# A change to a kernel

A Trainium2 kernel in Tile. Each change is traced through the code before it is run; then its result is given, and at the end why.

## The inputs

The reference program's inputs, by name, type and shape:

~~~text
x: float32 [16, 128, 128]
ctx_1024: float32 [16, 77, 128]
fside_BxSxS2_0: float32 [16, 128, 77]
mask_BxSxS2_ik1: int32 [16, 128, 77]
mask_BxS2_bf0: bool [16, 77]
mask_BxS2_bk0: bool [16, 77]
g_xattn: float32 [4]
g_ffn: float32 [4]
L0_xattn_wq_k: float32 [128, 128]
L0_xattn_wq_b: float32 [128]
L0_xattn_wk_k: float32 [128, 128]
L0_xattn_wk_b: float32 [128]
L0_xattn_wv_k: float32 [128, 128]
L0_xattn_wv_b: float32 [128]
L0_xattn_wo_k: float32 [128, 128]
L0_xattn_wo_b: float32 [128]
L0_ffn_gate_w: float32 [8, 128]
L0_ffn_w1: float32 [8, 128, 128]
L0_ffn_w2: float32 [8, 128, 128]
L1_xattn_Wq: float32 [128, 128]
L1_xattn_bq: float32 [128]
L1_xattn_Wk: float32 [128, 128]
L1_xattn_bk: float32 [128]
L1_xattn_Wv: float32 [128, 128]
L1_xattn_bv: float32 [128]
L1_xattn_Wo: float32 [128, 128]
L1_xattn_bo: float32 [128]
L1_ffn_router_w: float32 [8, 128]
L1_ffn_router_b: float32 [8]
L1_ffn_w1: float32 [8, 128, 512]
L1_ffn_b1: float32 [8, 512]
L1_ffn_w2: float32 [8, 512, 128]
L1_ffn_b2: float32 [8, 128]
L1_ffn_gamma: float32 [128]
L1_ffn_beta: float32 [128]
L2_xattn_Wq: float32 [128, 1024]
L2_xattn_bq: float32 [1024]
L2_xattn_Wk: float32 [128, 1024]
L2_xattn_bk: float32 [1024]
L2_xattn_Wv: float32 [128, 1024]
L2_xattn_bv: float32 [1024]
L2_xattn_Wo: float32 [1024, 128]
L2_xattn_bo: float32 [128]
L2_ffn_w1: float32 [512, 128]
L2_ffn_b1: float32 [512]
L2_ffn_w2: float32 [128, 512]
L2_ffn_b2: float32 [128]
L3_xattn_ln_g: float32 [128]
L3_xattn_ln_b: float32 [128]
L3_xattn_Wq: float32 [128, 512]
L3_xattn_Wkv: float32 [128, 1024]
L3_xattn_Wo: float32 [512, 128]
L3_ffn_Wr: float32 [128, 8]
L3_ffn_W1: float32 [8, 128, 512]
L3_ffn_b1: float32 [8, 512]
L3_ffn_W2: float32 [8, 512, 128]
L3_ffn_b2: float32 [8, 128]
~~~

## The kernel

This version passes the check below. Parts that the changes do not touch are left out, as marked.

~~~python
import math
from contextlib import ExitStack
import numpy as np
import concourse.bass as bass
import concourse.tile as tile
from concourse import mybir
from concourse.masks import make_identity
from concourse._compat import with_exitstack
F32 = mybir.dt.float32
F16 = mybir.dt.float16
BF16 = mybir.dt.bfloat16
F8 = mybir.dt.float8e4
# ... lines 13 to 16 left out
AX = mybir.AxisListType
PSUM = bass.MemoryType.PSUM
P = 128
B = 16
D = 128
SK = 77
NG = 4
GB = B // NG
GT = GB * P
GK = GB * SK
E = 8
# ... lines 28 to 40 left out
def kernel_body(ctx: ExitStack, tc: tile.TileContext, io):
    nc = tc.nc
    keep = ctx.enter_context(tc.tile_pool(name="keep", bufs=1))
    lnp = ctx.enter_context(tc.tile_pool(name="lnp", bufs=1))
    sm = ctx.enter_context(tc.tile_pool(name="sm", bufs=4))
    ps = ctx.enter_context(tc.tile_pool(name="ps", bufs=2, space=PSUM))
    def load(name, shape, src, dtype=F32, pool=keep, eng=None, **kw):
        t = pool.tile(shape, dtype, name=name, **kw)
        (eng or nc.sync).dma_start(out=t, in_=src)
        return t
    x = []
    for g in range(NG):
        x.append(load(f"x{g}", [P, GB, D], io["x"][g * GB:(g + 1) * GB].rearrange("b s d -> s b d")))
    cols = load("cols", [P, NCOL], io["cols"], eng=nc.scalar)
    w01 = load("w01", [P, 8, D], io["w01"], eng=nc.scalar)
    ctxT = load("ctxT", [P, B * SK], io["ctxT"], eng=nc.scalar)
    rows = load("rows", [P, NROW], io["rows"].partition_broadcast(P), eng=nc.scalar)
    ident = keep.tile([P, P], F32, name="ident")
    make_identity(nc, ident)
# ... lines 60 to 78 left out
    qb = keep.tile([P, 10], F32, name="qb")
    S8, S64 = 1.0 / math.sqrt(8.0), 0.125
    nc.vector.tensor_scalar(qb[:, 0:1], cols[:, C_BQ0:C_BQ0 + 1], S8, None, op0=ALU.mult)
    nc.vector.tensor_scalar(qb[:, 1:2], cols[:, C_BQ1:C_BQ1 + 1], S8, None, op0=ALU.mult)
    nc.vector.tensor_scalar(qb[:, 2:10], cols[:, C_BQ2:C_BQ2 + 8], S64, None, op0=ALU.mult)
    def gated_row(name, at, gate):
        t = keep.tile([P, D], F32, name=name)
        nc.vector.tensor_scalar(t, rows[:, at:at + D], tg[:, gate:gate + 1], None, op0=ALU.mult)
# ... lines 87 to 90 left out
    def rstd_of(var):
        v = sm.tile([P, GB], F32, name="ln_v")
        nc.vector.tensor_scalar(v, var, EPS, None, op0=ALU.add)
        lg = sm.tile([P, GB], F32, name="ln_lg")
        nc.scalar.activation(lg, v, AF.Ln)
        r0 = sm.tile([P, GB], F32, name="ln_r0")
        nc.scalar.activation(r0, lg, AF.Exp, scale=-0.5)
        t = sm.tile([P, GB], F32, name="ln_t")
        nc.vector.tensor_tensor(t, v, r0, ALU.mult)
        nc.vector.tensor_tensor(t, t, r0, ALU.mult)
        nc.vector.tensor_scalar(t, t, -0.5, 1.5, op0=ALU.mult, op1=ALU.add)
        r = sm.tile([P, GB], F32, name="ln_r")
        nc.vector.tensor_tensor(r, r0, t, ALU.mult)
        return r
    def norm_steps(out, src):
        mem = {}
        def stats():
            mem["mv"] = sm.tile([P, GB, 2], F32, name="ln_mv")
            st = sm.tile([P, GB, 6], F32, name="ln_st")
            for i in range(GB):
                nc.vector.bn_stats(st[:, i, :], src()[:, i, :])
                nc.vector.bn_aggr(mem["mv"][:, i, :], st[:, i, :])
        def rstd():
            mem["r"] = rstd_of(mem["mv"][:, :, 1])
        def scaled():
            o = out()
            for i in range(GB):
                nc.vector.tensor_scalar(o[:, i, :], src()[:, i, :], mem["mv"][:, i, 0:1], mem["r"][:, i:i + 1],
                                        op0=ALU.subtract, op1=ALU.mult)
        return [stats, rstd, scaled]
    def transposed(src, affine=False):
        tp = ps.tile([P, GB, P], F32, tag="M", name="tp")
        for i in range(GB):
            nc.tensor.transpose(tp[:, i, :], src[:, i, :], ident)
        out = lnp.tile([P, GT], F32, tag="xT", name="xT", bufs=4)
        flat = tp.rearrange("p a b -> p (a b)")
        if affine:
            nc.vector.tensor_scalar(out, flat, cols[:, C_LNG:C_LNG + 1], cols[:, C_LNB:C_LNB + 1],
                                    op0=ALU.mult, op1=ALU.add)
        else:
            nc.scalar.copy(out, flat)
        return out
    def layer_norm_steps(mem, g, twice=False):
        def fresh():
            mem["xn"] = lnp.tile([P, GB, D], F32, tag="xn", name="xn", bufs=3)
            return mem["xn"]
        steps = norm_steps(fresh, lambda: x[g])
        if twice:
            first = {}
            def keep_first():
                first["xn"] = mem["xn"]
            more = norm_steps(fresh, lambda: first["xn"])
            steps = steps + [lambda: (keep_first(), more[0]())] + more[1:]
        return steps
    def layer_norm(g):
        mem = {}
# ... lines 147 to 158 stand in the diff
        def run(self):
# ... lines 160 to 207 stand in the diff
            piece = (rest.reshape(1).view(np.uint32) & np.uint32(0xFFFF0000)).view(np.float32)[0]
            pieces.append(float(piece))
            rest = np.float32(rest - piece)
        digit = wk.tile([P, 1], F32, name=f"{name}d", bufs=1)
        nc.gpsimd.memset(digit, 0.0)
        for r in range(0, P, apart):
            nc.gpsimd.memset(digit[r:r + 3], pieces[0])
            for n in (1, 2):
                nc.gpsimd.affine_select(out=digit[r:r + 3], in_=digit[r:r + 3], pattern=[[0, 1]],
                                        compare_op=ALU.is_gt, fill=pieces[n], base=n, channel_multiplier=-1)
        t = wk.tile([P, B, SK], BF16, name=name, bufs=1)
        nc.gpsimd.tensor_scalar(t.rearrange("p b k -> p (b k)"), mask, sub, digit, op0=ALU.subtract, op1=ALU.mult)
        return t
    def add_key_penalty(S, j, rows_of, pen, b):
        nc.tensor.matmul(S[:, j, 0:4 * SK], lhsT=ones16[rows_of],
                         rhs=pen[rows_of, b, :].unsqueeze(1).to_broadcast([rows_of.stop - rows_of.start, 4, SK]),
                         start=True, stop=False)
    def gate_bias(layer, g):
        nc.gpsimd.tensor_tensor(x[g], x[g], gbo[layer].unsqueeze(1).to_broadcast([P, GB, D]), ALU.add)
# ... lines 227 to 233 stand in the diff
        keys = ctxT[:, g * GK:(g + 1) * GK]
        mem = {}
        def queries():
            xT = transposed(mem["xn"])
            gate_bias(layer, g)
            q_ps = ps.tile([P, GT], F32, tag="M", name="q_ps")
            nc.tensor.matmul(q_ps, lhsT=w01[:, w, :], rhs=xT, start=True, stop=True)
            mem["q"] = wk.tile([P, GT], F32, tag="qs", name="qs")
            nc.scalar.activation(mem["q"], q_ps, AF.Identity, bias=qb[:, layer:layer + 1], scale=S8)
# ... lines 243 to 249 stand in the diff
                                    headmask.unsqueeze(2).to_broadcast([P, 4, GK]), ALU.mult)
        def values(i):
            v_ps = ps.tile([P, D], F32, tag="M", name="v_ps")
            nc.tensor.matmul(v_ps[:SK], lhsT=keys[:, i * SK:(i + 1) * SK], rhs=w01[:, w + 2, :], start=True, stop=True)
# ... lines 254 to 281 stand in the diff
            mem["rT", i] = wk.tile([16, P], F32, tag="rT", name="rT")
            nc.scalar.copy(mem["rT", i], r_ps[:16])
        def sums_spread(i):
            r_ps = ps.tile([P, P], F32, tag="M", name="r_ps")
# ... lines 286 to 326 stand in the diff
        c0 = 4 * half
        keys = ctxT[:, g * GK:(g + 1) * GK]
        own = {}
        def queries(c):
            if c == 0:
                own["q"] = wk.tile([P, 4, GT], F32, tag="q", name="q")
            q_ps = ps.tile([P, GT], F32, tag="M", name="q_ps")
            nc.tensor.matmul(q_ps, lhsT=wq[:, (c0 + c) * P:(c0 + c + 1) * P], rhs=mem["xT"], start=True, stop=True)
            if has_bias:
                nc.scalar.activation(own["q"][:, c, :], q_ps, AF.Identity, bias=qb[:, 2 + c0 + c:3 + c0 + c], scale=S64)
            else:
                nc.scalar.activation(own["q"][:, c, :], q_ps, AF.Copy, scale=S64)
        def keys_of(c):
            if c == 0:
                own["k"] = wk.tile([P, 4, GK], F32, tag="k", name="k")
            k_ps = ps.tile([P, GK], F32, tag="M", name="k_ps")
            nc.tensor.matmul(k_ps, lhsT=wkv[:, (c0 + c) * P:(c0 + c + 1) * P], rhs=keys, start=True, stop=True)
            if has_bias:
                nc.vector.tensor_scalar(own["k"][:, c, :], k_ps, cols[:, C_BK2 + c0 + c:C_BK2 + c0 + c + 1], None, op0=ALU.add)
            else:
                nc.vector.tensor_copy(own["k"][:, c, :], k_ps)
        def values(i):
            v_ps = ps.tile([P, 512], F32, tag="M", name="v_ps")
            at = width + half * 512
            nc.tensor.matmul(v_ps[:SK], lhsT=keys[:, i * SK:(i + 1) * SK], rhs=wkv[:, at:at + 512], start=True, stop=True)
            own["v", i] = wk.tile([P, 512], F32, tag="v", name="v", bufs=4)
            if has_bias:
                nc.vector.tensor_tensor(own["v", i][:SK], v_ps[:SK], rows[:SK, R_BV2 + half * 512:R_BV2 + half * 512 + 512],
# ... lines 355 to 361 stand in the diff
                    add_key_penalty(S, a, at, penalty, g * GB + i)
            for c in range(4):
                for a, at in enumerate(halves):
# ... lines 365 to 377 stand in the diff
            y = ps.tile([P, D], F32, tag="M", name="y")
            for c in range(4):
# ... lines 380 to 392 stand in the diff
        ex = pool.tile([P, B, E], F32, name="r_ex")
        nc.vector.tensor_tensor(ex, lg, mx.unsqueeze(2).to_broadcast([P, B, E]), ALU.subtract)
        nc.scalar.activation(ex, ex, AF.Exp)
        sums = pool.tile([P, B], F32, name="r_sums")
        nc.vector.tensor_reduce(sums, ex, axis=AX.X, op=ALU.add)
        rs = pool.tile([P, B], F32, name="r_rs")
        nc.vector.reciprocal(rs, sums)
        pr = pool.tile([P, B, E], F32, name="r_pr")
        nc.vector.tensor_tensor(pr, ex, rs.unsqueeze(2).to_broadcast([P, B, E]), ALU.mult)
        return pr
    early = ExitStack()
    f0w = early.enter_context(tc.tile_pool(name="f0w", bufs=1))
    with tc.tile_pool(name="a0", bufs=2) as wk, tc.manual_schedule():
        m0 = load("m0", [P, B, SK], io["mask0"].rearrange("b q k -> q b k"), dtype=I32, pool=wk, bufs=1)
        gp = load("gp", [P, B, SK], io["fside"].rearrange("b q k -> q b k"), pool=wk, bufs=1)
        gw0 = load("gw0", [P, E], io["gw0"], pool=f0w)
        w1 = load("w1_0", [P, E, P], io["w1_0"], pool=f0w)
        w2 = load("w2_0", [P, E, P], io["w2_0"], pool=f0w)
        m1 = load("m1", [P, B * SK], io["mask1"].bitcast(U8).partition_broadcast(P), dtype=U8)
        m3 = load("m3", [P, B * SK], io["mask3"].bitcast(U8).partition_broadcast(P), dtype=U8)
        vxs = []
        for n in range(GB):
            vxs.append(wk.tile([P, 4, 160], F32, name=f"vx{n}", bufs=1))
# ... lines 416 to 425 stand in the diff
            t = f0.tile(shape, dtype, name=name)
            nc.gpsimd.memset(t, 1.0)
            for pattern, op, base, cm in selects:
                nc.gpsimd.affine_select(out=t, in_=t, pattern=pattern, compare_op=op, fill=0.0, base=base,
                                        channel_multiplier=cm)
            return t
        earlier = ones_and("earlier", [P, E, E], F32, ([[1, E], [-1, E]], ALU.is_gt, 0, 0))
        above = ones_and("above", [P, P], BF16, ([[1, P]], ALU.is_gt, 0, -1))
# ... lines 434 to 438 left out
        lane = f0.tile([P, 1], I32, name="lane")
        nc.gpsimd.iota(lane, pattern=[[0, 1]], base=0, channel_multiplier=1)
        lane16 = f0.tile([P, 1], I32, name="lane16")
        nc.vector.tensor_scalar(lane16, lane, 15, None, op0=ALU.bitwise_and)
# ... lines 443 to 445 left out
        lg = ps.tile([P, B, E], F32, tag="M", name="lg")
        for g in range(NG):
            _, xT = layer_norm(g)
            xTs.append(xT)
            for i in range(GB):
                nc.tensor.matmul(lg[:, g * GB + i, :], lhsT=xT[:, i * P:(i + 1) * P], rhs=gw0, start=True, stop=True)
        pr = softmax8(lg, f0)
        wide = [P, B, E, E]
        p_other = pr.unsqueeze(2).to_broadcast(wide)
        p_own = pr.unsqueeze(3).to_broadcast(wide)
        before = f0.tile(wide, F32, name="before")
        tie = f0.tile(wide, F32, name="tie")
        nc.vector.tensor_tensor(tie, p_other, p_own, ALU.is_equal)
        nc.vector.tensor_tensor(tie, tie, earlier.unsqueeze(1).to_broadcast(wide), ALU.mult)
# ... lines 460 to 462 left out
        nc.vector.tensor_reduce(rank, before, axis=AX.X, op=ALU.add)
        nc.vector.tensor_tensor(before, before, p_other, ALU.mult)
        mass = f0.tile([P, B, E], F32, name="mass")
        nc.vector.tensor_reduce(mass, before, axis=AX.X, op=ALU.add)
# ... lines 467 to 469 left out
        R = f0.tile([P, B, E], F32, name="R")
        nc.vector.tensor_tensor(R, pr, rank, ALU.subtract)
        nc.vector.tensor_tensor(R, R, chosen, ALU.mult)
        nc.vector.tensor_scalar(chosen, chosen, 1.0, 1e9, op0=ALU.subtract, op1=ALU.mult)
        nc.vector.tensor_tensor(R, R, chosen, ALU.add)
        RB = f0.tile([P, B, P], F32, name="RB")
        for g in range(NG):
            rx = f0.tile([P, GB, E, 16], F32, name="rx", bufs=2)
            nc.vector.tensor_copy(rx, R[:, g * GB:(g + 1) * GB, :].unsqueeze(3).to_broadcast([P, GB, E, 16]))
            T = ps.tile([P, GB, P], F32, tag="T", name="T")
            for i in range(GB):
                nc.tensor.transpose(T[:, i, :], rx[:, i].rearrange("p e j -> p (e j)"), ident)
            nc.vector.tensor_copy(RB[:, g * GB:(g + 1) * GB, :], T)
        low = f0.tile([P, 1], F32, name="low0")
        nc.vector.memset(low, -16.0)
        for level in range(RLEV):
            step = 16.0 ** -level
            cut = sm.tile([P, 1], F32, name="cut")
            nc.vector.scalar_tensor_tensor(cut, offs, step, low, op0=ALU.mult, op1=ALU.add)
            hit = f0.tile([P, B * P], F32, name="hit")
            cnt = sm.tile([P, 1], F32, name="cnt")
            nc.vector.tensor_scalar(hit, RB.rearrange("p b t -> p (b t)"), cut, 0.0, op0=ALU.is_ge, op1=ALU.add,
                                    accum_out=cnt)
            full = sm.tile([P, 1], F32, name="full")
            nc.vector.tensor_scalar(full, cnt, float(CAP), None, op0=ALU.is_ge)
            k_ps = ps.tile([P, 1], F32, tag="M", name="k_ps")
            nc.tensor.matmul(k_ps, lhsT=block.rearrange("p e j -> p (e j)"), rhs=full, start=True, stop=True)
            new = f0.tile([P, 1], F32, name=f"low{level + 1}")
            nc.vector.scalar_tensor_tensor(new, k_ps, step, low, op0=ALU.mult, op1=ALU.add)
            low = new
        cutd = f0.tile([P, E], F32, name="cutd")
        nc.vector.tensor_scalar(cutd, first, low, None, op0=ALU.mult)
        c_ps = ps.tile([P, E], F32, tag="M", name="c_ps")
# ... lines 503 to 506 left out
        at = f0.tile([P, B, E], BF16, name="at")
        cb = cuts.unsqueeze(1).to_broadcast([P, B, E])
        nc.vector.tensor_tensor(over, R, cb, ALU.is_gt)
        nc.vector.tensor_tensor(at, R, cb, ALU.is_equal)
        o_ps = ps.tile([P, B, E], F32, tag="M", name="o_ps")
# ... lines 512 to 514 left out
        nc.vector.tensor_reduce(room, o_ps.rearrange("p b e -> p e b"), axis=AX.X, op=ALU.add)
        nc.vector.tensor_scalar(room, room, -1.0, float(CAP), op0=ALU.mult, op1=ALU.add)
        n_ps = ps.tile([P, B * E], F32, tag="M", name="n_ps")
# ... lines 518 to 522 left out
        nc.vector.tensor_tensor(fits, n_ps.rearrange("p (b e) -> p b e", e=E),
                                room.unsqueeze(1).to_broadcast([P, B, E]), ALU.is_lt)
        nc.vector.tensor_tensor(fits, fits, at, ALU.mult)
        nc.vector.tensor_tensor(fits, fits, over, ALU.add)
        sc = f0.tile([P, B, E], F32, name="sc")
        nc.vector.tensor_tensor(sc, fits, pr, ALU.mult)
        nc.vector.tensor_scalar(sc, sc, tg[:, 4:5], None, op0=ALU.mult)
        hT = {}
        for g in range(NG):
            for e in range(E):
                h_ps = ps.tile([P, GT], F32, tag=("M", "T")[e % 2], name="h_ps")
                nc.tensor.matmul(h_ps, lhsT=w1[:, e, :], rhs=xTs[g], start=True, stop=True)
                hT[g, e] = f0.tile([P, GT], F32, name=f"h0_{g}_{e}")
                nc.scalar.activation(hT[g, e], h_ps, AF.Gelu)
        for g in range(NG):
            for i in range(GB):
                t = g * GB + i
                for e0 in range(0, E, 4):
                    y = ps.tile([P, 4, D], F32, tag=("M", "T")[e0 // 4], name="y")
# ... lines 542 to 544 left out
                    for e in range(4):
                        nc.vector.scalar_tensor_tensor(x[g][:, i, :], y[:, e, :], sc[:, t, e0 + e:e0 + e + 1],
                                                       x[g][:, i, :], op0=ALU.mult, op1=ALU.add)
    early.close()
    late = ctx.enter_context(tc.tile_pool(name="late", bufs=1))
    w1f1 = load("w1f1", [P, 4 * P], io["w1f1"], pool=late)
    w2f1 = load("w2f1", [P, 4, D], io["w2f1"].rearrange("(c p) d -> p c d", p=P), pool=late)
    wq2 = load("wq2", [P, 1024], io["wq2"], pool=late)
    wkv2 = load("wkv2", [P, 2048], io["wkv2"], pool=late)
    wo2 = load("wo2", [P, 8, D], io["wo2"].rearrange("(c p) d -> p c d", p=P), pool=late)
    w1f2 = load("w1f2", [P, 4 * P], io["w1f2"], pool=late)
    w2f2 = load("w2f2", [P, 4, D], io["w2f2"].rearrange("(c p) d -> p c d", p=P), pool=late)
    wq3 = load("wq3", [P, 512], io["wq3"], pool=late)
    wkv3 = load("wkv3", [P, 1024], io["wkv3"], pool=late)
    wo3 = load("wo3", [P, 4, D], io["wo3"].rearrange("(c p) d -> p c d", p=P), pool=late)
    wr3 = load("wr3", [P, E], io["wr3"], pool=late)
    b2f3 = load("b2f3", [E, D], io["b2f3"], pool=late)
    w3 = ctx.enter_context(tc.tile_pool(name="w3", bufs=2))
    def expert(e):
        a = load("w1f3", [P, 4 * P], io["w1f3"][e], pool=w3)
        b = load("w2f3", [P, 4, D], io["w2f3"][e].rearrange("(c p) d -> p c d", p=P), pool=w3)
        return a, b
    def first_expert_group(plan, tick, g, wk):
        mem = {}
        def shifted():
            mem["xT"] = transposed(mem["xn"])
            nc.gpsimd.tensor_tensor(mem["xn"], mem["xn"],
                                    rows[:, R_B2F1:R_B2F1 + D].unsqueeze(1).to_broadcast([P, GB, D]), ALU.add)
            mem["h"] = wk.tile([P, 4, GT], F32, tag="h", name="h", bufs=1)
        def hidden(c):
            h_ps = ps.tile([P, GT], F32, tag="M", name="h_ps")
            nc.tensor.matmul(h_ps, lhsT=w1f1[:, c * P:(c + 1) * P], rhs=mem["xT"], start=True, stop=True)
            b1 = cols[:, C_B1F1 + c:C_B1F1 + c + 1]
            if c % 2:
                nc.vector.tensor_scalar(mem["h"][:, c, :], h_ps, b1, 0.0, op0=ALU.add, op1=ALU.max)
            else:
                nc.scalar.activation(mem["h"][:, c, :], h_ps, AF.Relu, bias=b1)
        def out():
            y = ps.tile([P, GB, D], F32, tag="M", name="y")
            for i in range(GB):
                for c in range(4):
                    nc.tensor.matmul(y[:, i, :], lhsT=mem["h"][:, c, i * P:(i + 1) * P], rhs=w2f1[:, c, :],
                                     start=(c == 0), stop=(c == 3))
            mem["z"] = wk.tile([P, GB, D], F32, tag="z", name="z", bufs=1)
            nc.vector.tensor_tensor(mem["z"], y, mem["xn"], ALU.add)
        def added():
            zn = mem["z"]
# ... lines 592 to 604 stand in the diff
            mem["xT"] = transposed(mem["xn"])
            mem["h"] = wk.tile([P, 4, GT], F8, tag="hq", name="hq", bufs=1)
        def hidden(c):
            h_ps = ps.tile([P, GT], F32, tag="M", name="h_ps")
            nc.tensor.matmul(h_ps, lhsT=w1f2[:, c * P:(c + 1) * P], rhs=mem["xT"], start=True, stop=True)
            nc.vector.tensor_scalar(mem["h"][:, c, :], h_ps, cols[:, C_B1F2 + c:C_B1F2 + c + 1], 0.0,
                                    op0=ALU.add, op1=ALU.max, saturate=False)
        def out():
            y = ps.tile([P, GB, D], F32, tag="M", name="y")
            for i in range(GB):
                for c in range(4):
                    nc.tensor.matmul(y[:, i, :], lhsT=mem["h"][:, c, i * P:(i + 1) * P], rhs=w2q[:, c, :],
                                     start=(c == 0), stop=(c == 3))
# ... lines 618 to 628 stand in the diff
        def turned():
            mem["xT"] = transposed(mem["xn"], affine=twice)
# ... lines 631 to 642 stand in the diff
            vxs.append(wk.tile([P, 4, 160], F32, name=f"vx{n}", bufs=1))
            nc.gpsimd.memset(vxs[n], 0.0)
        w2q = wk.tile([P, 4, D], F8, name="w2q", bufs=1)
        nc.vector.tensor_copy(w2q, w2f2, saturate=False)
# ... lines 647 to 660 stand in the diff
        lg = ps.tile([P, B, E], F32, tag="M", name="lg")
        for g in range(NG):
            _, xT = layer_norm(g)
            xTs.append(xT)
            for i in range(GB):
                nc.tensor.matmul(lg[:, g * GB + i, :], lhsT=xT[:, i * P:(i + 1) * P], rhs=wr3, start=True, stop=True)
        pr = softmax8(lg, f3)
        pm = f3.tile([P, B], F32, name="pm")
        nc.vector.tensor_reduce(pm, pr, axis=AX.X, op=ALU.max)
        ei = f3.tile([P, E], I32, name="ei")
# ... lines 671 to 673 left out
        efb = ef.unsqueeze(1).to_broadcast([P, B, E])
        pmb = pm.unsqueeze(2).to_broadcast([P, B, E])
        ix = f3.tile([P, B, E], F32, name="ix")
        nc.vector.tensor_tensor(ix, pr, pmb, ALU.is_lt)
        nc.vector.tensor_scalar(ix, ix, float(E), None, op0=ALU.mult)
        nc.vector.tensor_tensor(ix, ix, efb, ALU.add)
        least = f3.tile([P, B], F32, name="least")
        nc.vector.tensor_reduce(least, ix, axis=AX.X, op=ALU.min)
        wt = f3.tile([P, B, E], F32, name="wt")
        nc.vector.tensor_tensor(wt, efb, least.unsqueeze(2).to_broadcast([P, B, E]), ALU.is_equal)
        nc.vector.tensor_tensor(wt, wt, pmb, ALU.mult)
        nc.vector.tensor_scalar(wt, wt, tg[:, 7:8], None, op0=ALU.mult)
        for g in range(NG):
            T = ps.tile([P, GB, P], F32, tag="T", name="T")
            for i in range(GB):
                nc.tensor.transpose(T[:E, i, :], wt[:, g * GB + i, :], ident)
            wT = wk.tile([P, GB, P], F32, name="wT")
            nc.scalar.copy(wT[:E], T[:E])
            y = ps.tile([P, 2, GB, D], F32, tag="S", name="y")[:, 0]
# ... lines 693 to 695 left out
        for e in range(E):
            we1, we2 = ahead.pop(0)
            if e + 2 < E:
                ahead.append(expert(e + 2))
            for g in range(NG):
                hT3 = wk.tile([P, 4, GT], F32, name="hT3")
                for c in range(4):
                    h_ps = ps.tile([P, GT], F32, tag=("M", "T")[c % 2], name="h_ps")
                    nc.tensor.matmul(h_ps, lhsT=we1[:, c * P:(c + 1) * P], rhs=xTs[g], start=True, stop=True)
                    nc.scalar.activation(hT3[:, c, :], h_ps, AF.Gelu,
                                         bias=cols[:, C_B1F3 + 4 * e + c:C_B1F3 + 4 * e + c + 1])
                y = ps.tile([P, 2, GB, D], F32, tag="S", name="y")[:, 0]
# ... lines 708 to 711 left out
                for i in range(GB):
                    t = g * GB + i
                    nc.vector.scalar_tensor_tensor(x[g][:, i, :], y[:, i, :], wt[:, t, e:e + 1], x[g][:, i, :],
                                                   op0=ALU.mult, op1=ALU.add)
                if e == E - 1:
                    nc.sync.dma_start(out=io["out"][g * GB:(g + 1) * GB].rearrange("b s d -> s b d"), in_=x[g])
def _laid_out(a):
# ... lines 719 to 721 left out
    def split(v):
        return v.reshape(-1, P).T
    cols = np.concatenate(
# ... lines 725 to 727 left out
        + [split(a["L3_ffn_b1"])], axis=1)
# ... lines 729 to 731 left out
    w01 = np.stack([a[n] for n in ("L0_xattn_wq_k", "L0_xattn_wk_k", "L0_xattn_wv_k", "L0_xattn_wo_k",
                                   "L1_xattn_Wq", "L1_xattn_Wk", "L1_xattn_Wv", "L1_xattn_Wo")], axis=1)
    return {
        "x": c(a["x"]),
        "ctxT": c(a["ctx_1024"].transpose(2, 0, 1).reshape(D, B * SK)),
# ... lines 737 to 741 left out
        "gw0": c(a["L0_ffn_gate_w"].T),
        "w1_0": c(a["L0_ffn_w1"].transpose(2, 0, 1)), "w2_0": c(a["L0_ffn_w2"].transpose(2, 0, 1)),
        "w1f1": c(a["L1_ffn_w1"][0]), "w2f1": c(a["L1_ffn_w2"][0]),
        "wq2": c(a["L2_xattn_Wq"]),
        "wkv2": c(np.concatenate([a["L2_xattn_Wk"], a["L2_xattn_Wv"]], axis=1)), "wo2": c(a["L2_xattn_Wo"]),
        "w1f2": c(a["L2_ffn_w1"].T), "w2f2": c(a["L2_ffn_w2"].T),
        "wq3": c(a["L3_xattn_Wq"]), "wkv3": c(a["L3_xattn_Wkv"]), "wo3": c(a["L3_xattn_Wo"]),
        "wr3": c(a["L3_ffn_Wr"]), "b2f3": c(a["L3_ffn_b2"]),
        "w1f3": c(a["L3_ffn_W1"]), "w2f3": c(a["L3_ffn_W2"]),
    }
def kernel(**inputs):
# ... lines 753 to 757 left out
    io = {n: nc.dram_tensor(f"in_{n}", a.shape, mybir.dt.from_np(a.dtype), kind="ExternalInput").ap()
          for n, a in arrays.items()}
    io["out"] = nc.dram_tensor("out_x", (B, P, D), F32, kind="ExternalOutput").ap()
    with tile.TileContext(nc) as tc:
        kernel_body(tc, io)
    r = run_bass_kernel_spmd(nc, [{f"in_{n}": a for n, a in arrays.items()}], core_ids=[0])
    return r.results[0]["out_x"]
~~~

## The check

Each version is built for the chip and then run in the instruction-level simulator with its race detector on. The run must end, and the outputs must be finite and agree with the reference within bounds. A version can fail by a data race, a semaphore race, a deadlock, NaN or inf, wrong values, a read of memory that it has not written, or a refusal by the build. The simulator fills memory that was never written with NaN and refuses most reads of bytes that still belong to an earlier tile. Tile gives a tile its slot at its first write; tiles of one tag take their slots in the order in which the code first writes them, while other ready work may be reordered; a deadlock over slots is found when the kernel is built. The race detector takes semaphore waits and drains, with what follows from them, as order. Queue order serves between TensorE's matmuls and transposes, except in the row-tile case below; on another engine it does not order a compute instruction's write after an earlier compute instruction's read, whatever the distance. It also counts as data races, when nothing orders them, two engines on one PSUM bank and 32-partition quadrant, reads included; two matmuls from different row tiles of one tiling mode into one bank and quadrant; and two Pool instructions in which different Q7 cores both read or both write the same 16 partitions, the cores being counted from each operand's start partition. A wait on an engine's compute instruction covers its earlier compute instructions. Most reads of SBUF or PSUM bytes last written under another tensor's name are refused, padding included.

## Change 1, to the kernel above

~~~diff
--- before.py
+++ after.py
@@ -147,12 +147,12 @@
         for step in layer_norm_steps(mem, g):
             step()
         return mem["xn"], transposed(mem["xn"])
-    SC, QP, OUT, KV, YP, MID, TR = range(7)
+    SLOTS = ("Sb", "qb", "Ts", "Eb", "Ob", "kb", "Ss", "vb", "Os", "ms", "yb", "Es", "mid", "Tb")
     class Plan:
         def __init__(self):
             self.steps = {}
         def add(self, tick, slot, fn, *args):
-            self.steps.setdefault((tick, slot), []).append((fn, args))
+            self.steps.setdefault((tick, SLOTS.index(slot)), []).append((fn, args))
         def spread(self, tick, slot, fns, each=1):
             for n, fn in enumerate(fns):
                 self.add(tick + n // each, slot, fn)
@@ -160,48 +160,24 @@
             for at in sorted(self.steps):
                 for fn, args in self.steps[at]:
                     fn(*args)
-    def unit(plan, tick, wk, scores, source, weights, out):
-        mem = {}
-        def soft():
-            S = ps.tile([P, 2, 512], F32, tag="S", name="S")
-            scores(S)
-            src, head = source(S)
-            nmx = sm.tile([P, 2, 4], F32, name="nmx")
-            nc.vector.tensor_reduce(nmx, src, axis=AX.X, op=ALU.max, negate=True)
-            mem["pr"] = wk.tile([P, 8, SK], F32, tag="pr", name="pr")
-            mem["s"] = sm.tile([P, 8], F32, name="s")
-            for h in range(8):
-                nc.scalar.activation(mem["pr"][:, h, :], head(h), AF.Exp, bias=nmx[:, h // 4, h % 4:h % 4 + 1],
-                                     accum_out=mem["s"][:, h:h + 1])
-        def weigh():
-            mem["pw"] = weights(mem["pr"], mem["s"])
-        def turn():
-            mem["pT"] = []
-            for j in range(2):
-                T = ps.tile([P, 4, P], F32, tag="T", name="T")
-                for h in range(4):
-                    nc.tensor.transpose(T[:SK, h, :], mem["pw"][:, j * 4 + h, :], ident)
-                pT = wk.tile([P, 4, P], F32, tag="pT", name="pT", bufs=5)
-                if j == 0:
-                    nc.scalar.copy(pT[:SK], T[:SK])
-                else:
-                    nc.vector.tensor_copy(pT[:SK], T[:SK])
-                mem["pT"].append(pT)
-        plan.add(tick, SC, soft)
-        plan.add(tick, MID, weigh)
-        plan.add(tick + 1, TR, turn)
-        plan.add(tick + 2, OUT, lambda: out(mem["pT"]))
-    def in_bank(S):
+    def less_max(wk, lane, S, bufs):
         S4 = S[:, :, 0:4 * SK].rearrange("p a (c k) -> p a c k", k=SK)
-        return S4, lambda h: S4[:, h // 4, h % 4, :]
-    def normalized_weights(wk):
-        def weights(pr, s):
-            rinv = sm.tile([P, 8], F32, name="rinv")
-            nc.vector.reciprocal(rinv, s)
-            pw = wk.tile([P, 8, SK], F32, tag="pw", name="pw")
-            nc.gpsimd.tensor_tensor(pw, pr, rinv.unsqueeze(2).to_broadcast([P, 8, SK]), ALU.mult)
-            return pw
-        return weights
+        mx = sm.tile([P, 2, 4], F32, name="mx")
+        nc.vector.tensor_reduce(mx, S4, axis=AX.X, op=ALU.max)
+        pr = wk.tile([P, 8, SK], F32, tag=f"pr{lane}", name="pr", bufs=bufs)
+        nc.vector.tensor_tensor(pr.rearrange("p (a c) k -> p a c k", a=2), S4,
+                                mx.unsqueeze(3).to_broadcast([P, 2, 4, SK]), ALU.subtract)
+        return pr
+    def turned_weights(wk, lane, pw):
+        pTs = []
+        for j in range(2):
+            T = ps.tile([P, 4, P], F32, tag="T", name="T")
+            for h in range(4):
+                nc.tensor.transpose(T[:SK, h, :], pw[:, j * 4 + h, :], ident)
+            pT = wk.tile([P, 4, P], F32, tag=f"pT{lane}", name="pT", bufs=6 if lane == "s" else 4)
+            nc.scalar.copy(pT[:SK], T[:SK])
+            pTs.append(pT)
+        return pTs
     def key_penalty(wk, name, mask, sub, value, apart):
         pieces, rest = [], np.float32(value)
         for _ in range(3):
@@ -227,7 +203,7 @@
     def gate(layer, g, i, y):
         nc.vector.scalar_tensor_tensor(x[g][:, i, :], y, tg[:, layer:layer + 1], x[g][:, i, :],
                                        op0=ALU.mult, op1=ALU.add)
-    def small_group(plan, tick, layer, g, wk, vxs, penalty, lead, group_prob=None):
+    def small_group(plan, tick, layer, g, wk, vxs, lead, pen, strips_pen=None, group_prob=None):
         w = 4 * layer
         bk = (C_BK0, C_BK1)[layer]
         bv = (R_BV0, R_BV1)[layer]
@@ -243,7 +219,7 @@
         def keys_of():
             k_ps = ps.tile([P, GK], F32, tag="M", name="k_ps")
             nc.tensor.matmul(k_ps, lhsT=w01[:, w + 1, :], rhs=keys, start=True, stop=True)
-            kT = wk.tile([P, GK], F32, tag="ks", name="ks")
+            kT = wk.tile([P, GK], F32, tag="ks", name="ks", bufs=1)
             nc.scalar.activation(kT, k_ps, AF.Identity, bias=cols[:, bk:bk + 1])
             mem["k"] = wk.tile([P, 4, GK], F32, tag="k", name="kx")
             nc.gpsimd.tensor_tensor(mem["k"], kT.unsqueeze(1).to_broadcast([P, 4, GK]),
@@ -254,28 +230,35 @@
             bias = rows[:SK, bv:bv + D].rearrange("p (r h d) -> p r h d", h=4, d=8)
             nc.vector.tensor_tensor(vxs[i][:SK].rearrange("p r (h c) -> p r h c", c=40)[:, :, :, 0:8],
                                     v_ps[:SK].rearrange("p (r h d) -> p r h d", h=4, d=8), bias, ALU.add)
-        def scores(i, half, S):
+        def scores(i, half):
+            b = g * GB + i
+            S = ps.tile([P, 2, 512], F32, tag="S", name="S")
             strips = [slice(32 * (2 * half + j), 32 * (2 * half + j) + 32) for j in range(2)]
-            if group_prob is None:
-                for j, r in enumerate(strips):
-                    add_key_penalty(S, j, r, penalty, g * GB + i)
+            for j, r in enumerate(strips):
+                if strips_pen is not None:
+                    add_key_penalty(S, j, r, strips_pen, b)
+                else:
+                    nc.tensor.matmul(S[:, j, 0:4 * SK], lhsT=ident, rhs=pen[:, b, :].unsqueeze(1).to_broadcast([P, 4, SK]),
+                                     start=True, stop=False)
             for j, r in enumerate(strips):
                 nc.tensor.matmul(S[:, j, 0:4 * SK], lhsT=mem["q"][r, i * P:(i + 1) * P],
-                                 rhs=mem["k"][r, :, i * SK:(i + 1) * SK], start=group_prob is not None, stop=True)
-        def masked(i, S):
-            S4, _ = in_bank(S)
-            L = wk.tile([P, 8, SK], F32, tag="L", name="L")
-            L4 = L.rearrange("p (a c) k -> p a c k", a=2)
-            pen = penalty[:, g * GB + i, :].unsqueeze(1).unsqueeze(1).to_broadcast([P, 2, 4, SK])
-            nc.vector.tensor_tensor(L4, S4, pen, ALU.add)
-            return L4, lambda h: L[:, h, :]
-        def weighted(i, half, pr, s):
+                                 rhs=mem["k"][r, :, i * SK:(i + 1) * SK], start=False, stop=True)
+            mem["pr", i, half] = less_max(wk, "s", S, 4)
+        def exps(i, half):
+            pr = mem["pr", i, half]
+            nc.scalar.activation(pr, pr, AF.Exp)
+            mem["ex", i, half] = pr
+            if group_prob is not None:
+                pw = wk.tile([P, 8, SK], F32, tag="pws", name="pw", bufs=3)
+                nc.gpsimd.tensor_tensor(pw, pr, group_prob[:, g * GB + i, :].unsqueeze(1).to_broadcast([P, 8, SK]), ALU.mult)
+                mem["pr", i, half] = pw
+        def sums(i, half):
             if half == 0:
+                mem["s", i] = sm.tile([P, 16], F32, name="ss")
+            nc.vector.tensor_reduce(mem["s", i][:, 8 * half:8 * half + 8], mem["ex", i, half], axis=AX.X, op=ALU.add)
+            if half == 1:
                 mem["rinv", i] = sm.tile([P, 16], F32, name="rinvs")
-            nc.vector.reciprocal(mem["rinv", i][:, 8 * half:8 * half + 8], s)
-            pw = wk.tile([P, 8, SK], F32, tag="pw", name="pw")
-            nc.gpsimd.tensor_tensor(pw, pr, group_prob[:, g * GB + i, :].unsqueeze(1).to_broadcast([P, 8, SK]), ALU.mult)
-            return pw
+                nc.vector.reciprocal(mem["rinv", i], mem["s", i])
         def sums_turned(i):
             r_ps = ps.tile([P, P], F32, tag="M", name="r_ps")
             nc.tensor.transpose(r_ps[:16], mem["rinv", i], ident)
@@ -286,41 +269,35 @@
             nc.tensor.matmul(r_ps, lhsT=byhead, rhs=mem["rT", i], start=True, stop=True)
             mem["R", i] = wk.tile([P, P], F32, tag="R", name="R")
             nc.scalar.copy(mem["R", i], r_ps)
-        def out(i, half, pT):
-            if half == 0:
-                mem["aT", i] = wk.tile([P, P], F32, tag="aTs", name="aTs", bufs=3)
+        def turn(i, half):
+            mem["pT", i, half] = turned_weights(wk, "s", mem["pr", i, half])
+        def out(i):
+            mem["aT", i] = wk.tile([P, P], F32, tag="aTs", name="aTs")
             O = ps.tile([P, P], F32, tag="M", name="O")
             for h in range(4):
-                for j in range(2):
-                    r = 2 * half + j
+                for r in range(4):
                     nc.tensor.matmul(O[32 * r:32 * r + 32, :], lhsT=vxs[i][:SK, r, 32 * h:32 * h + 32],
-                                     rhs=pT[j][:SK, h, :], start=(h == 0), stop=(h == 3))
-            own = slice(64 * half, 64 * half + 64)
-            nc.scalar.copy(mem["aT", i][own], O[own])
-            if half == 1 and group_prob is not None:
-                nc.gpsimd.tensor_tensor(mem["aT", i], mem["aT", i], mem["R", i], ALU.mult)
+                                     rhs=mem["pT", i, r // 2][r % 2][:SK, h, :], start=(h == 0), stop=(h == 3))
+            nc.vector.tensor_tensor(mem["aT", i], O, mem["R", i], ALU.mult)
         def project(i):
             y = ps.tile([P, D], F32, tag="M", name="y")
             nc.tensor.matmul(y, lhsT=mem["aT", i], rhs=w01[:, w + 3, :], start=True, stop=True)
             gate(layer, g, i, y)
-        plan.spread(tick - lead, MID, layer_norm_steps(mem, g))
-        plan.add(tick - lead + 3, QP, queries)
-        plan.add(tick - lead + 2, KV, keys_of)
+        plan.spread(tick - lead, "mid", layer_norm_steps(mem, g))
+        plan.add(tick - lead + 3, "qb", queries)
+        plan.add(tick - lead + 2, "kb", keys_of)
         for i in range(GB):
+            t = tick + 2 * i
             for half in range(2):
-                t = tick + 2 * i + half
-                if group_prob is None:
-                    unit(plan, t, wk, lambda S, i=i, half=half: scores(i, half, S), in_bank,
-                         normalized_weights(wk), lambda pT, i=i, half=half: out(i, half, pT))
-                else:
-                    unit(plan, t, wk, lambda S, i=i, half=half: scores(i, half, S), lambda S, i=i: masked(i, S),
-                         lambda pr, s, i=i, half=half: weighted(i, half, pr, s),
-                         lambda pT, i=i, half=half: out(i, half, pT))
-            plan.add(tick + 2 * i, KV, values, i)
-            if group_prob is not None:
-                plan.add(tick + 2 * i + 2, KV, sums_turned, i)
-                plan.add(tick + 2 * i + 3, QP, sums_spread, i)
-            plan.add(tick + 2 * i + 4, YP, project, i)
+                plan.add(t + half, "Ss", scores, i, half)
+                plan.add(t + half, "Es", exps, i, half)
+                plan.add(t + half + 1, "kb", sums, i, half)
+                plan.add(t + half + 2, "Ts", turn, i, half)
+            plan.add(t + 2, "ms", values, i)
+            plan.add(t + 2, "ms", sums_turned, i)
+            plan.add(t + 3, "ms", sums_spread, i)
+            plan.add(t + 4, "Os", out, i)
+            plan.add(t + 5, "ms", project, i)
     def big_pass(plan, tick, layer, g, half, mem, wk, wq, wkv, wo, penalty):
         has_bias = layer == 2
         width = 1024 if layer == 2 else 512
@@ -355,7 +332,8 @@
                                         ALU.add)
             else:
                 nc.vector.tensor_copy(own["v", i][:SK], v_ps[:SK])
-        def scores(i, S):
+        def scores(i):
+            S = ps.tile([P, 2, 512], F32, tag="S", name="S")
             halves = [slice(0, 64), slice(64, 128)]
             if penalty is not None:
                 for a, at in enumerate(halves):
@@ -365,13 +343,25 @@
                     nc.tensor.matmul(S[:, a, c * SK:(c + 1) * SK], lhsT=own["q"][at, c, i * P:(i + 1) * P],
                                      rhs=own["k"][at, c, i * SK:(i + 1) * SK], start=penalty is None,
                                      stop=penalty is None or c == 3)
-        def out(i, pT):
+            own["pr", i] = less_max(wk, "b", S, 2)
+        def exps(i):
+            nc.scalar.activation(own["pr", i], own["pr", i], AF.Exp)
+        def weigh(i):
+            s = sm.tile([P, 8], F32, name="sb")
+            nc.vector.tensor_reduce(s, own["pr", i], axis=AX.X, op=ALU.add)
+            rinv = sm.tile([P, 8], F32, name="rinv")
+            nc.vector.reciprocal(rinv, s)
+            own["pw", i] = wk.tile([P, 8, SK], F32, tag="pwb", name="pw")
+            nc.gpsimd.tensor_tensor(own["pw", i], own["pr", i], rinv.unsqueeze(2).to_broadcast([P, 8, SK]), ALU.mult)
+        def turn(i):
+            own["pT", i] = turned_weights(wk, "b", own["pw", i])
+        def out(i):
             O = ps.tile([P, 4, P], F32, tag="M", name="O")
             for c in range(4):
                 for a in range(2):
                     h = 2 * c + a
                     nc.tensor.matmul(O[64 * a:64 * a + 64, c, :], lhsT=own["v", i][:SK, h * 64:(h + 1) * 64],
-                                     rhs=pT[a][:SK, c, :], start=True, stop=True)
+                                     rhs=own["pT", i][a][:SK, c, :], start=True, stop=True)
             own["aT", i] = wk.tile([P, 4, P], F32, tag="aT", name="aT")
             nc.scalar.copy(own["aT", i], O)
         def project(i):
@@ -380,13 +370,16 @@
                 nc.tensor.matmul(y, lhsT=own["aT", i][:, c, :], rhs=wo[:, c0 + c, :], start=(c == 0), stop=(c == 3))
             gate(layer, g, i, y)
         for c in range(4):
-            plan.add(tick - 4 + c, QP, queries, c)
-            plan.add(tick - 4 + c, KV, keys_of, c)
+            plan.add(tick - 4 + c, "qb", queries, c)
+            plan.add(tick - 4 + c, "kb", keys_of, c)
         for i in range(GB):
-            unit(plan, tick + i, wk, lambda S, i=i: scores(i, S), in_bank, normalized_weights(wk),
-                 lambda pT, i=i: out(i, pT))
-            plan.add(tick + i, KV, values, i)
-            plan.add(tick + i + 3, YP, project, i)
+            plan.add(tick + i, "Sb", scores, i)
+            plan.add(tick + i, "Eb", exps, i)
+            plan.add(tick + i, "mid", weigh, i)
+            plan.add(tick + i + 1, "Tb", turn, i)
+            plan.add(tick + i, "vb", values, i)
+            plan.add(tick + i + 2, "Ob", out, i)
+            plan.add(tick + i + 3, "yb", project, i)
     def softmax8(lg, pool):
         mx = pool.tile([P, B], F32, name="r_mx")
         nc.vector.tensor_reduce(mx, lg, axis=AX.X, op=ALU.max)
@@ -416,10 +409,11 @@
             nc.gpsimd.memset(vxs[n], 0.0)
         pen0 = wk.tile([P, B, SK], F32, name="pen0", bufs=1)
         nc.gpsimd.tensor_scalar(pen0, m0, 1.0, 1e9, op0=ALU.subtract, op1=ALU.mult)
+        tc.no_sync_barrier()
         nc.scalar.preload_act_table_set(LN_EXP)
         plan = Plan()
         for g in range(NG):
-            small_group(plan, 8 + 8 * g, 0, g, wk, vxs, pen0, 7, group_prob=gp)
+            small_group(plan, 8 + 8 * g, 0, g, wk, vxs, 7, pen0, group_prob=gp)
         plan.run()
     with tc.tile_pool(name="f0", bufs=1) as f0:
         def ones_and(name, shape, dtype, *selects):
@@ -592,13 +586,13 @@
             nc.gpsimd.tensor_tensor(zn, zn, ggamma.unsqueeze(1).to_broadcast([P, GB, D]), ALU.mult)
             nc.gpsimd.tensor_tensor(x[g], x[g], gbeta.unsqueeze(1).to_broadcast([P, GB, D]), ALU.add)
             nc.gpsimd.tensor_tensor(x[g], x[g], zn, ALU.add)
-        plan.spread(tick - 3, MID, layer_norm_steps(mem, g))
-        plan.add(tick, QP, shifted)
+        plan.spread(tick - 3, "mid", layer_norm_steps(mem, g))
+        plan.add(tick, "qb", shifted)
         for c in range(4):
-            plan.add(tick + 1, (QP, QP, KV, KV)[c], hidden, c)
-        plan.add(tick + 2, YP, out)
-        plan.spread(tick + 2, MID, norm_steps(lambda: mem["z"], lambda: mem["z"]))
-        plan.add(tick + 4, MID, added)
+            plan.add(tick + 1, ("qb", "kb", "vb", "vb")[c], hidden, c)
+        plan.add(tick + 2, "yb", out)
+        plan.spread(tick + 2, "mid", norm_steps(lambda: mem["z"], lambda: mem["z"]))
+        plan.add(tick + 4, "mid", added)
     def quantized_group(plan, tick, g, wk):
         mem = {}
         def turned():
@@ -618,11 +612,11 @@
             yq = wk.tile([P, GB, D], F16, tag="yq", name="yq", bufs=1)
             nc.vector.tensor_tensor(yq, y, b2q.unsqueeze(1).to_broadcast([P, GB, D]), ALU.add)
             nc.vector.scalar_tensor_tensor(x[g], yq, tg[:, 6:7], x[g], op0=ALU.mult, op1=ALU.add)
-        plan.spread(tick - 2, MID, layer_norm_steps(mem, g), each=2)
-        plan.add(tick, QP, turned)
+        plan.spread(tick - 2, "mid", layer_norm_steps(mem, g), each=2)
+        plan.add(tick, "qb", turned)
         for c in range(4):
-            plan.add(tick, KV, hidden, c)
-        plan.add(tick + 1, YP, out)
+            plan.add(tick, ("Ob", "kb", "vb", "ms")[c], hidden, c)
+        plan.add(tick + 1, "yb", out)
     def big_group(plan, tick, layer, g, wk, wq, wkv, wo, penalty):
         mem = {}
         twice = layer == 3
@@ -631,12 +625,14 @@
             if layer == 2:
                 gate_bias(layer, g)
         steps = layer_norm_steps(mem, g, twice)
-        plan.spread(tick - 8, MID, steps, each=2 if twice else 1)
-        plan.add(tick - 5, QP, turned)
+        plan.spread(tick - 8, "mid", steps, each=2 if twice else 1)
+        plan.add(tick - 5, "qb", turned)
         for half in range(2 if layer == 2 else 1):
             big_pass(plan, tick + 4 * half, layer, g, half, mem, wk, wq, wkv, wo, penalty)
     with tc.tile_pool(name="mid", bufs=2) as wk, tc.manual_schedule():
-        pen1 = key_penalty(wk, "pen1", m1, 0.0, -1e30, 32)
+        pen1 = wk.tile([P, B, SK], F32, name="pen1", bufs=1)
+        nc.gpsimd.tensor_scalar(pen1.rearrange("p b k -> p (b k)"), m1, -1e30, None, op0=ALU.mult)
+        pen1s = key_penalty(wk, "pen1s", m1, 0.0, -1e30, 32)
         pen3 = key_penalty(wk, "pen3", m3, 1.0, FMAX, 64)
         vxs = []
         for n in range(GB):
@@ -647,14 +643,15 @@
         b2q = wk.tile([P, D], F16, name="b2q", bufs=1)
         nc.vector.tensor_copy(b2q, rows[:, R_B2F2:R_B2F2 + D])
         ahead = [expert(e) for e in range(2)]
+        tc.no_sync_barrier()
         nc.scalar.preload_act_table_set(LN_EXP)
         plan = Plan()
         for g in range(NG):
-            small_group(plan, 8 + 8 * g, 1, g, wk, vxs, pen1, 7)
-            first_expert_group(plan, 24 + 8 * g, g, wk)
-            big_group(plan, 40 + 8 * g, 2, g, wk, wq2, wkv2, wo2, None)
-            quantized_group(plan, 52 + 8 * g, g, wk)
-            big_group(plan, (72, 76, 80, 85)[g], 3, g, wk, wq3, wkv3, wo3, pen3)
+            small_group(plan, 8 + 8 * g, 1, g, wk, vxs, 7, pen1, strips_pen=pen1s if g == 3 else None)
+            first_expert_group(plan, 22 + 8 * g, g, wk)
+            big_group(plan, 34 + 8 * g, 2, g, wk, wq2, wkv2, wo2, None)
+            quantized_group(plan, 46 + 8 * g, g, wk)
+            big_group(plan, (66, 70, 74, 79)[g], 3, g, wk, wq3, wkv3, wo3, pen3)
         plan.run()
     with tc.tile_pool(name="f3", bufs=2) as wk, tc.tile_pool(name="f3r", bufs=1) as f3:
         xTs = []
~~~

### Trace

1. The hunks, in order.
   - Slot constants become `SLOTS`, fourteen names. `Plan.add` sorts on `SLOTS.index(slot)`, so inside a tick Sb=0, qb=1, Ts=2, Eb=3, Ob=4, kb=5, Ss=6, vb=7, Os=8, ms=9, yb=10, Es=11, mid=12, Tb=13.
   - `unit`, `in_bank` and `normalized_weights` go. `less_max` (SBUF tag `pr{lane}`, `mx` in `sm`) and `turned_weights` (PSUM T, SBUF tag `pT{lane}`) come.
   - `small_group` takes `pen` and `strips_pen`. `ks` gets bufs=1, `scores` accumulates the penalty through `ident`, and `exps`, `sums`, `turn` and `out` are split.
   - `big_pass` gets `scores`, `exps`, `weigh`, `turn` and `out` as separate steps, with tags `prb`, `pwb`, `pTb`.
   - The a0 and mid pools get `tc.no_sync_barrier()`; mid gains `pen1` (F32) beside `pen1s`.
   - Expert, quantized and big groups use the new slot names. Their starts move from 24, 40, 52 and (72,76,80,85) to 22, 34, 46 and (66,70,74,79), while small groups stay at 8+8g.

2. Is the penalty matmul legal and equal to the old sum? `lhsT=ident, rhs=pen[:, b, :]...` contracts 128 rows, giving pen[q, k] repeated four times, 308 columns of a 512-column bank. It has `start=True`; the strip product follows with `start=False`. The Trainium skill's PSUM page has the first matmul clear the bits of its bank and quadrants and the later one add, so the sum is right. The masks are finite, -1e9 or -1e30, and 0 times them is 0.

3. Do two row tiles of one mode meet in a bank? For half 0, j=0 writes bank 0 from rows 0 to 31, and j=1 writes bank 1 from rows 32 to 63. The identity product uses the full array, another tiling mode. For g=3 of layer 1 the penalty uses the same strip `r` as the product. Neither is the counted collision.

4. Who writes the bytes of the new names? `pr` comes from `less_max`, all 8×77 columns, before `Exp`. `mem["s", i]` is written in two 8-column halves, at ticks t+1 and t+2 in kb, and its reciprocal follows half 1. `sums_turned` is at t+2 in ms, 9 after 5. `R` is written at t+3 and read at t+4. `O` receives all four 32-partition strips before `tensor_tensor(mem["aT", i], O, mem["R", i], ...)`. That operation has one PSUM input, which VectorE accepts. No unwritten read appears.

5. Slots of the new small tags. `pTs` has 6: pairs are written at t+2 and t+3, and at t+4 Ts (2) the next pair makes six, then Os (8) frees four. Just enough. `prs` has 4: written at tick τ, read by Ts at τ+2, so two are held when τ+2's Ss arrives. `pws` has 3: written at Es, read at Ts two ticks on. `aTs` has 2: written at t+4, read at t+5, next at t+6. All close.

6. Slots of the new big tags. `pwb` has 2: written in mid (12) of tick t, read in Tb (13) of t+1, after the t+1 tile is written, so two live. `pTb` has 4: written in Tb of t+1, read in Ob (4) of t+2. `aT` is written in Ob and read in yb a tick later, two live. `v` has 4, with three live at most. These close.

7. Does the earlier start of the big groups fit the tags that were not renamed? The pool is `tc.tile_pool(name="mid", bufs=2)`. Tag `k` serves both `wk.tile([P, 4, GK], F32, tag="k", name="kx")` of the small group and `own["k"] = wk.tile([P, 4, GK], F32, tag="k", name="k")` of the big pass. Neither passes bufs, so two slots serve both.

8. Lives of `kx`. It is written at `plan.add(tick - lead + 2, "kb", keys_of)`, tick-5. It is last read by `scores` of i=3, half=1, at tick+7, slot Ss.
   - g=0 (tick 8): 3 to 15.
   - g=1 (16): 11 to 23.
   - g=2 (24): 19 to 31.
   - g=3 (32): 27 to 39.
   At tick 27 `kx1` is done, so `kx3` takes its slot. Two are then live from 27 to 31.

9. Lives of the big `k`. `plan.add(tick - 4 + c, "kb", keys_of, c)` with tick 34 and c=0 writes `own["k"]` at tick 30, kb. It is read by `scores` at 34 to 37. At tick 30, kb (5), `kx2` still has reads at Ss (6) of ticks 30 and 31, and `kx3` has reads to 39. That is a third live tile for two slots. Before the change the first big `k` came at tick 36, after 31, and its second at 40, after 39, so at most two were live.

10. Is it only a stall? The code stands under `tc.manual_schedule()`, and `Plan.run` calls the steps in tick order, which is read here as the issue order. The write of `k` is VectorE's `tensor_scalar` from `k_ps`. It needs a slot released by the reads of `kx2` on TensorE, of which the last, tick 31 half 1, is later in the code. Under `tc.manual_schedule()` VectorE keeps the written order, so everything after it waits: `less_max` of tick 30 frees no S slot, and `k_ps` stays in M. TensorE may run on to tick 30's scores, but on the way to tick 31's scores it issues further M tiles, among them the `sums_turned`, `values`, `q_ps` and `k_ps` of c=1. With two M slots and one held by `k_ps`, the `values` evacuation at tick 30 (ms) is VectorE's and is stuck behind the wait. TensorE therefore cannot reach the tick 31 reads of `kx2`. The cycle is closed.

11. The same at half 1: `k` at tick 34 meets `kx3` (to 39) and half 0's `k` (to 37), again three for two slots. `q` needs only two: half 0 ends at 37, half 1 starts at 34 and the next group at 38.

12. Space. Added in mid: `pen1` 4928, four more score tiles 9856, five more `pT` tiles 10240, `R` and `rT` 2048, less 1744. That is about 25 KB. `NROW`, `NCOL` and other keep tiles are left out, so the total cannot be formed.

13. Weighing. Values, PSUM accumulation and the new tags close. The slot count of tag `k` fails in code order on every run, at tick 30. The one doubt is whether the builder moves tick 31's scores ahead under `manual_schedule`. A deadlock over slots, found at the build, is the forecast.

Verdict before the run: it deadlocks (chance of passing: 11 in 100).

### Result

The version deadlocked.

~~~text
DeadlockException: Deadlock detected!
Tile w1f3_8483 (needed by I-8484, InstDMACopy from kernel.py::49) is waiting for a slot of tag 'w1f3' (without tag= or offset=, a tile's tag is its name) of pool 'w3' (bufs=2); all of that tag's slots are held by w1f3_2657, w1f3_2661.
Tile w2f3_8485 (needed by I-8486, InstDMACopy from kernel.py::49) is waiting for a slot of tag 'w2f3' (without tag= or offset=, a tile's tag is its name) of pool 'w3' (bufs=2); all of that tag's slots are held by w2f3_2659, w2f3_2663.
Tile k_3892 (needed by I-3895, InstTensorScalarPtr from kernel.py::322) is waiting for a slot of tag 'k' (without tag= or offset=, a tile's tag is its name) of pool 'mid' (bufs=2); all of that tag's slots are held by kx_3196, kx_3691.
Tile v_ps_3927 (needed by I-3928, InstMatmult from kernel.py::229) is waiting for a slot of tag 'M' of pool 'ps' (bufs=2); all of that tag's slots are held by O_3909, k_ps_3893.
If the tiles on a line above must be live at the same time, raise bufs= for their tag or give some of them another tag.
  line 758, in kernel: with tile.TileContext(nc) as tc:
~~~

## Trying a fix

Steps 9 and 10 found it: `k_3892` is the first big `k`, `kx_3196` and `kx_3691` are `kx2` and `kx3`; `O_3909` and `k_ps_3893` block `v_ps_3927`. The `w3` lines merely follow. A third `k` slot keeps the earlier starts; two `prs` slots suffice and pay its bytes.

~~~diff
--- before.py
+++ after.py
@@ -222,5 +222,5 @@
             kT = wk.tile([P, GK], F32, tag="ks", name="ks", bufs=1)
             nc.scalar.activation(kT, k_ps, AF.Identity, bias=cols[:, bk:bk + 1])
-            mem["k"] = wk.tile([P, 4, GK], F32, tag="k", name="kx")
+            mem["k"] = wk.tile([P, 4, GK], F32, tag="k", name="kx", bufs=3)
             nc.gpsimd.tensor_tensor(mem["k"], kT.unsqueeze(1).to_broadcast([P, 4, GK]),
                                     headmask.unsqueeze(2).to_broadcast([P, 4, GK]), ALU.mult)
@@ -244,5 +244,5 @@
                 nc.tensor.matmul(S[:, j, 0:4 * SK], lhsT=mem["q"][r, i * P:(i + 1) * P],
                                  rhs=mem["k"][r, :, i * SK:(i + 1) * SK], start=False, stop=True)
-            mem["pr", i, half] = less_max(wk, "s", S, 4)
+            mem["pr", i, half] = less_max(wk, "s", S, 2)
         def exps(i, half):
             pr = mem["pr", i, half]
@@ -316,5 +316,5 @@
         def keys_of(c):
             if c == 0:
-                own["k"] = wk.tile([P, 4, GK], F32, tag="k", name="k")
+                own["k"] = wk.tile([P, 4, GK], F32, tag="k", name="k", bufs=3)
             k_ps = ps.tile([P, GK], F32, tag="M", name="k_ps")
             nc.tensor.matmul(k_ps, lhsT=wkv[:, (c0 + c) * P:(c0 + c + 1) * P], rhs=keys, start=True, stop=True)
~~~

Three `k` tiles are live at ticks 30, 34 and 38, never four. A `prs` tile is last read in Ts two ticks after its write, before that tick's Ss, so two slots close. One `k` slot costs 4928 bytes and two `prs` slots return 4928, so both pools keep their size. The main doubt is whether the mid pool, about 25 KB larger than before, fits at all; the other tags count out in code order. Chance of passing: 70 in 100.

The patched version passed the check.

The run confirms the cure: the third `k` slot removes the cycle, and the earlier starts stay. No run tested the `prs` cut alone or showed that its bytes were needed. With the cut, the write of a third tile waits for the last read of the first. "A `prs` tile is last read in Ts" fails for layer 0, where `sums` reads it last, a tick after its write. The patched version was not run on a chip.

## Why change 1 failed

Rule, from the message: a tag's slots must cover its tiles that must be live at the same time, whichever stage they belong to.

In the passing kernel two slots were enough for `kx` and `k`, because the late start of the big groups put each new big `k` after an earlier `kx` had been read. The move of the starts took that away, while `bufs` of the pool stayed as it was.

On a chip. The build stops while the instructions are being ordered, so no program exists and nothing reaches a chip.

The trace in hindsight. The forecast was right, by the right cause; steps 7 to 9 and the wait of VectorE in step 10 decided it.

Step 5, `prs`: "two are held when τ+2's Ss arrives" is false: Ts (2) precedes Ss (6), so in layer 1 only the tile of τ+1 is held, and in layer 0, where `sums` in kb (5) reads last, none is. That is why two slots were enough in the patched version.

Step 6: "`v` has 4, with three live at most" overcounts: Ob (4) of t+2 reads the tile of t before vb (7) of t+2 writes, so the peak is two.

Step 10 missed O: the `values` evacuation is VectorE's, as it says, but that is not what stops TensorE. The `values` matmul before it already gets no M slot, both being held by O and `k_ps`.

The open doubt of step 13 is settled: the builder did not move tick 31's scores ahead. Step 12 gave the added bytes but no total; the patched version leaves them as they were, one `k` slot against two of `prs`, and its pass shows that they fit.

To carry over. When a change moves a stage's writes earlier or its reads later, list every tile that shares its tag, other stages' tiles of that tag included, and count those live at each write against `bufs`; then follow what waits on the same engine behind that write.
